# A change to a kernel

A Trainium2 kernel in raw Bass. Each change is traced through the code before it is run; then its result is given, and at the end why.

## The inputs

From the reference program:

~~~python
kernel_name = 'mk_adaln_attn_ffn_d1_seqx_r4_74dc9a'
~~~

The reference program's inputs, by name, type and shape:

~~~text
x: float32 [64, 64, 256]
itok_B_0_15: int32 [64]
itok_B_0_3: int32 [64]
L0_cond_weight: float32 [16, 256, 256]
L0_cond_bias: float32 [16, 256]
L0_attn_Wq: float32 [256, 256]
L0_attn_bq: float32 [256]
L0_attn_Aq: float32 [8, 256]
L0_attn_Bq: float32 [256, 8]
L0_attn_Wk: float32 [256, 256]
L0_attn_bk: float32 [256]
L0_attn_Ak: float32 [8, 256]
L0_attn_Bk: float32 [256, 8]
L0_attn_Wv: float32 [256, 256]
L0_attn_bv: float32 [256]
L0_attn_Av: float32 [8, 256]
L0_attn_Bv: float32 [256, 8]
L0_attn_Wo: float32 [256, 256]
L0_attn_bo: float32 [256]
L0_attn_Ao: float32 [8, 256]
L0_attn_Bo: float32 [256, 8]
L0_attn_rezero: float32 [1]
L0_cond2_lora_A: float32 [4, 16, 256]
L0_cond2_lora_B: float32 [4, 256, 16]
L0_cond2_lang_embed: float32 [4, 256]
L0_ffn_Ws1: float32 [256, 1024]
L0_ffn_bs1: float32 [1024]
L0_ffn_Ws2: float32 [512, 256]
L0_ffn_bs2: float32 [256]
L0_ffn_We1: float32 [12, 256, 1536]
L0_ffn_be1: float32 [12, 1536]
L0_ffn_We2: float32 [12, 768, 256]
L0_ffn_be2: float32 [12, 256]
L0_ffn_Wr: float32 [256, 12]
L0_ffn_br: float32 [12]
~~~

## The kernel

This version passes the check below. Parts that the changes do not touch are left out, as marked.

~~~python
import numpy as np
import concourse.bass as bass
from concourse import mybir
from contextlib import ExitStack
P = 128
B, S, D = 64, 64, 256
H, HD = 16, 16
NCAT, NLANG, RANK, LR = 16, 4, 16, 8
NE, HR, HS = 12, 768, 512
TAU = 1.5
TOK = B * S
NT = TOK // P
KC = D // P
U = 2 * P
NLR = NLANG * RANK
TW = NLR + NLANG + 1
TWP = 72
W_COL, ID_COL = TW, TW + 1
NS = (2 * TOK + NE * (P - 1)) // P
CH = 256
NJ = HR // CH
EW = 2 * HR
E2 = HR // P * D
RING = 5
NEG = -3.0e38
CONST_COLS = dict(ident=P, tri=P, kmask=2, kv=2, count_down=NE, tile_start=NT, slot_tile=NS)
def adaln_attn_moe(nc, args, out):
    f32, bf16, i32, u32 = mybir.dt.float32, mybir.dt.bfloat16, mybir.dt.int32, mybir.dt.uint32
    ALU, ACT, AX = mybir.AluOpType, mybir.ActivationFunctionType, mybir.AxisListType
    ds = bass.ds
# ... lines 31 to 35 left out
    with ctx:
        def sb(name, shape, dt=f32):
            return ctx.enter_context(nc.sbuf_tensor(name, shape, dt))
        def sem(name):
            return ctx.enter_context(nc.semaphore(name))
        x2_dram = nc.dram_tensor("x2_dram", [TOK, D], f32).ap()
        slot_rows = nc.dram_tensor("slot_rows", [NS * P, TWP], f32).ap()
        consts = sb("consts", [P, sum(CONST_COLS.values())])
        col, at = {}, 0
# ... lines 45 to 47 left out
        ident = col["ident"]
        w1m = sb("w1_merged", [P, NE * EW + 2 * HS])
        lrows = sb("token_rows", [P, NT, TWP])
        ltT = sb("token_rows_T", [P, TOK])
# ... lines 52 to 54 left out
        expert_of = sb("expert_of", [1, NS], i32)
        be2_bc = sb("be2_bc", [P, NE * D])
        stage = sb("stage", [P, NJ * 1024])
        bs2_bc = sb("bs2_bc", [P, D])
        arena = sb("arena", [P, NE * E2 + HS // P * D])
        class Cut:
            def __init__(self, tensor):
                self.tensor, self.at = tensor, 0
                self.flat = tensor[:, :] if len(tensor.shape) == 2 else tensor[:, :, :].rearrange("p a b -> p (a b)")
            def __call__(self, *shape, parts=P):
                n = 1
                for s in shape:
                    n *= s
                ap = self.flat[0:parts, self.at:self.at + n]
                self.at += n
                assert self.at <= self.flat.shape[1]
                if len(shape) == 1:
                    return ap
                names = "abcde"[:len(shape)]
                dims = {k: v for k, v in zip(names, shape)}
                return ap.rearrange(f"p ({' '.join(names)}) -> p {' '.join(names)}", **dims)
        cut = Cut(arena)
# ... lines 77 to 118 left out
        cut = Cut(be2_bc)
        r_a, r_b, r_m1, r_m2 = [cut(NT, NE) for _ in range(4)]
        r_max1, r_max2, r_s, r_d = [cut(NT) for _ in range(4)]
        r_n, r_tiles, r_end, r_base, r_one = [cut(NE) for _ in range(5)]
        r_et = cut(NS, NE)
        r_cmp = r_et.rearrange("p t e -> p (t e)")[:, 0:NE * NT].rearrange("p (e t) -> p e t", e=NE)
        r_ef = cut(NS)
        chosen = cut(NT * NE // 2).bitcast(bf16)
        cut = Cut(stage)
        stage_w = [stage[:, j * 1024:(j + 1) * 1024].rearrange("p (c n) -> p c n", c=KC) for j in range(NJ)]
        s_row = [cut(TWP) for _ in range(RING)]
        s_rowT = [cut(P) for _ in range(RING)]
        g_sb = [cut(CH) for _ in range(2)]
        act_sb = [cut(CH) for _ in range(3)]
        y_sb = [cut(D) for _ in range(2)]
        cut = Cut(lrows)
        y_sb += [cut(D) for _ in range(RING - 2)]
        g_sb.append(cut(CH))
        actT_sb = [cut(2, P) for _ in range(3)]
        cut = Cut(stage)
        sh_g = [cut(U) for _ in range(2)]
        sh_aT = [cut(HS // P, U) for _ in range(2)]
        c_x2 = [cut(D) for _ in range(2)]
        ws2 = arena[:, NE * E2:].rearrange("p (k n) -> p k n", n=D)
        ps = ctx.enter_context(nc.psum_tensor("ps", [P, 8, 512], f32))
# ... lines 144 to 158 left out
        d_stage = [sem(f"d_stage{j}") for j in range(NJ)]
        d_w2, d_be2, d_scatter, gate_col = sem("d_w2"), sem("d_be2"), sem("d_scatter"), sem("gate_col")
        merge_ps, merge_sb, r_gap, r_exp, r_chosen, r_rank, r_slots, r_gates, r_done = [sem(n) for n in (
            "merge_ps", "merge_sb", "r_gap", "r_exp", "r_chosen", "r_rank", "r_slots", "r_gates", "r_done")]
        d_row = [sem(f"d_row{s}") for s in range(RING)]
        d_add = sem("d_add")
        (rowT_ps, rowT_sb, h_ps, g_ok, act_ok, actT_ps, actT_ok, y_ps, y_ok) = [sem(n) for n in (
            "rowT_ps", "rowT_sb", "h_ps", "g_ok", "act_ok", "actT_ps", "actT_ok", "y_ps", "y_ok")]
        d_cx = [sem(f"d_cx{s}") for s in range(2)]
        d_out = [sem(f"d_out{s}") for s in range(2)]
        d_dummy, d_ws2 = sem("d_dummy"), sem("d_ws2")
        sh_ps, shg_ok, sha_ok, shy_ps, bs2_ok, comb_ok = [sem(n) for n in (
            "sh_ps", "shg_ok", "sha_ok", "shy_ps", "bs2_ok", "comb_ok")]
        names = "qkvo"
# ... lines 173 to 199 left out
        ALL_SETUP = 16 * len(loads)
# ... lines 201 to 206 left out
        def turn(i, odd):
            return 8 * i + (8 if odd else 16)
        def w1_cols(e, j):
            return ds(e * EW + j * 2 * CH, 2 * CH)
        n_merge = NE * NJ + HS // CH
        block = ctx.enter_context(nc.Block())
        @block.sync
        def _(sp):
# ... lines 215 to 217 left out
            def load_first(j, src):
                for c in range(KC):
                    sp.dma_start(stage_w[j][:, c, :].rearrange("p (g n) -> p g n", g=2),
                                 src[c * P:(c + 1) * P].rearrange("p (g n) -> p g n", g=2)[
                                     :, :, j * CH:(j + 1) * CH]).then_inc(d_stage[j], 16)
            def first_of(e):
                return a["L0_ffn_We1"][ds(e, 1), :, :].rearrange("o d n -> (o d) n")
# ... lines 225 to 241 left out
            def store_x2(i, odd):
                sp.wait_ge(x2_sb, i + 1)
                sp.dma_start(x2_dram[ds(i * P, P), :], x2[int(odd)]).then_inc(d_x2[int(odd)], 16)
# ... lines 245 to 280 left out
            def load_x2(n, v):
                sp.dma_start(c_x2[v], x2_dram[ds(n * P, P), :]).then_inc(d_cx[v], 16)
            def store_out(n, v):
                sp.wait_ge(comb_ok, n + 1)
                sp.dma_start(out_rows[ds(n * P, P), :], c_x2[v]).then_inc(d_out[v], 16)
            def load_second(e):
                src = a["L0_ffn_We2"][ds(e, 1), :, :].rearrange("o (k p) n -> p (o k) n", p=P)
                sp.dma_start(arena[:, ds(e * E2, E2)].rearrange("p (k n) -> p k n", n=D), src).then_inc(d_w2, 16)
            sp.wait_ge(merge_ps, n_merge)
            for v in range(2):
                load_x2(v, v)
            with sp.Fori(0, NE) as e:
# ... lines 293 to 295 left out
                for v in range(2):
                    sp.wait_ge(d_out[v], 16 * e + 16)
                    load_x2(2 * e + (v + 2), v)
            for u in range(NE, NT // 2):
                for v in range(2):
                    store_out(2 * u + v, v)
                if u < NT // 2 - 1:
                    for v in range(2):
                        sp.wait_ge(d_out[v], 16 * u + 16)
                        load_x2(2 * u + 2 + v, v)
            sp.wait_ge(r_done, 1)
            sp.dma_start(be2_bc[:, :], a["L0_ffn_be2"].rearrange("e n -> (e n)").partition_broadcast(P)
                         ).then_inc(d_be2, 16)
            def load_rows(t, s):
                if not (isinstance(t, int) and t < RING):
                    sp.wait_ge(d_add, 16 * t - 16 * (RING - 1))
                sp.dma_start(s_row[s], slot_rows[ds(t * P, P), :]).then_inc(d_row[s], 16)
            sp.wait_ge(d_scatter, 16 * 2 * NT)
            for v in range(2):
                sp.wait_ge(d_out[v], 16 * NT // 2)
            for s in range(RING):
                load_rows(s, s)
            with sp.Fori(1, NS // RING) as q:
                for s in range(RING):
                    load_rows(RING * q + s, s)
        @block.gpsimd
        def _(pool):
            zeros = lrows[:, 0, :]
            nc.gpsimd.memset(lrows[:, :, :], 0.0).then_inc(s_zero, 1)
            for s in range(2):
                nc.gpsimd.memset(vD[s], 0.0).then_inc(s_zero, 1)
            nc.gpsimd.memset(ones_b[:, :], 1.0).then_inc(s_zero, 1)
            nc.gpsimd.memset(trow, 1.0).then_inc(s_zero, 1)
            def residual(i, odd):
                s = int(odd)
                pool.wait_ge(d_x[s], turn(i, odd))
                if not (isinstance(i, int) and i < 2):
                    pool.wait_ge(x2_sb, i - 1)
                nc.gpsimd.tensor_tensor(x_res[s], x_in[s], bo_rz, ALU.add).then_inc(xbo_sb, 1)
            def residual_c(i, odd):
                s = int(odd)
                pool.wait_ge(c_ok, i + 1)
                pool.wait_ge(xbo_sb, i + 1)
                nc.gpsimd.tensor_tensor(x_res[s], x_res[s], c_sb, ALU.add).then_inc(xres_sb, 1)
            def keep(i):
                pool.wait_ge(t_sb, i + 1)
                nc.gpsimd.tensor_copy(lrows[:, ds(i, 1), 0:NLR].rearrange("p o n -> p (o n)"),
                                      trow[:, 0:NLR]).then_inc(kept_t, 1)
                pool.wait_ge(tT_sb, i + 1)
                nc.gpsimd.tensor_copy(ltT[0:TW, ds(i * P, P)], trowT[0:TW, :]).then_inc(kept_tT, 1)
            pool.wait_ge(s_hot, 1)
            residual(0, False)
            residual(1, True)
            residual_c(0, False)
            residual_c(1, True)
            pool.wait_ge(s_zero, 1)
            nc.gpsimd.iota(tok_id[:, :], pattern=[[P, NT + 1]], base=0, channel_multiplier=1).then_inc(s_id, 1)
            pool.wait_ge(s_id, 1)
            nc.gpsimd.tensor_copy(lrows[:, 0, ID_COL:ID_COL + 1].bitcast(i32), tok_id[:, NT:NT + 1]).then_inc(s_id, 1)
            pool.wait_ge(s_id, 2)
            pool.dma_start(slot_rows.rearrange("(t p) n -> p t n", p=P),
                           zeros.unsqueeze(1).to_broadcast([P, NS, TWP])).then_inc(d_zero, 16)
            pool.dma_start(out_rows[TOK:TOK + P, :], lrows[:, :, :].rearrange("p t n -> p (t n)")[:, TWP:TWP + D]
                           ).then_inc(d_dummy, 16)
            pool.wait_ge(d_zero, 16)
            pool.wait_ge(d_dummy, 16)
            nc.gpsimd.tensor_copy(lrows[:, :, ID_COL:ID_COL + 1].rearrange("p t o -> p (t o)").bitcast(i32),
                                  tok_id[:, 0:NT]).then_inc(s_id, 1)
            nc.gpsimd.memset(lrows[:, :, TW - 1:TW], 1.0).then_inc(s_id, 1)
            nc.gpsimd.tensor_copy(lrows[:, :, NLR:NLR + NLANG], lang_hot).then_inc(s_id, 1)
            def tile_steps(i, odd, last=False):
                if not last:
                    residual(i + 1, not odd)
                    residual_c(i + 1, not odd)
                keep(i - 1)
# ... lines 371 to 377 left out
            keep(NT - 1)
            pool.wait_ge(kept_t, NT)
            pool.wait_ge(s_id, 5)
            pool.wait_ge(r_gates, 1)
            for k in range(2):
                pool.wait_ge(r_slots, k + 1)
                nc.gpsimd.tensor_copy(lrows[:, :, W_COL:W_COL + 1].rearrange("p t o -> p (t o)"),
                                      gate[:, k, :]).then_inc(gate_col, 1)
                pool.wait_ge(gate_col, k + 1)
                for i in range(NT):
                    pool.indirect_dma_start(slot_rows, bass.IndirectOffsetOnAxis(slot[:, k, i:i + 1], 0),
                                            lrows[:, i, :], None).then_inc(d_scatter, 16)
                pool.wait_ge(d_scatter, 16 * NT * (k + 1))
            for v in range(2):
                pool.wait_ge(d_out[v], 16 * NT // 2)
            def add_rows(t, s):
                pool.wait_ge(y_ok, t + 1)
                if t > 0:
                    pool.wait_ge(d_add, 16 * t)
                pool.wait_ge(d_dummy, 16)
                pool.indirect_dma_start(out_rows,
                                        bass.IndirectOffsetOnAxis(s_row[s][:, ID_COL:ID_COL + 1].bitcast(u32), 0),
                                        y_sb[s], None, compute_op=ALU.add).then_inc(d_add, 16)
            for t in range(NS):
                add_rows(t, t % RING)
            pool.wait_ge(d_add, 16 * NS)
        @block.scalar
        def _(act):
            copy = nc.scalar.copy
            for dst, src in loads[1::2]:
                with nc.allow_non_contiguous_dma(reason="a few hundred words of biases, embeddings and ids"):
                    act.dma_start(dst, src).then_inc(d_setup, 16)
            def merge_copy(n, dst):
                act.wait_ge(merge_ps, n + 1)
                copy(dst, ps[0:NLR + NLANG, 6, :]).then_inc(merge_sb, 1)
            act.wait_ge(s_sp1, 1)
            copy(aT, ps[:, 0, 0:KC * NLR].rearrange("p (c n) -> p c n", c=KC))
            copy(wr[0:NLR + NLANG, :], ps[0:NLR + NLANG, 0, 256:256 + NE]).then_inc(s_sp1c, 1)
            act.wait_ge(s_sp1, 2)
            nc.scalar.mul(bT, ps[0:LR, 2:4, :].rearrange("p t (n m) -> p (t n) m", m=D), 1.0 / LR).then_inc(s_bT, 1)
            for n in range(4):
                act.wait_ge(s_mrg, n + 1)
                src = ps[:, n, :].rearrange("p (c n) -> p c n", c=KC)
                if n < 3:
                    copy(wm[n], src).then_inc(s_mrgc, 1)
                else:
                    nc.scalar.activation(wm[n], src, ACT.Copy, scale=rz).then_inc(s_mrgc, 1)
            act.wait_ge(s_hot, 1)
            def xT_copy(i):
                act.wait_ge(xT_ps, i + 1)
                copy(xT, ps[:, 5, 0:D].rearrange("p (c n) -> p c n", c=KC)).then_inc(xT_sb, 1)
            def cT_copy(i):
                act.wait_ge(cT_ps, i + 1)
                copy(cT, ps[:, 5, 0:D].rearrange("p (c n) -> p c n", c=KC)).then_inc(cT_sb, 1)
            def q_copy(i):
                act.wait_ge(q_ps, i + 1)
                for m in range(KC):
                    last = nc.scalar.activation(qT[:, m, :], ps[:, 5, D + m * P:D + (m + 1) * P], ACT.Identity,
                                                bias=bq_quarter[:, m:m + 1], scale=0.25)
                last.then_inc(q_sb, 1)
            def exps(i):
                act.wait_ge(shift_sb, i + 1)
                nc.scalar.activation(probs, probs, ACT.Exp).then_inc(prob_sb, 1)
            def pT_copy(i):
                act.wait_ge(pT_ps, 2 * i + 1)
                copy(probsT[:, 0:4, :].rearrange("p a n -> p (a n)"), ps[:, 0, :]).then_inc(pTa_sb, 1)
            def oT_copy(i):
                act.wait_ge(oT_ps, i + 1)
                copy(oT, ps[:, 7, 0:D].rearrange("p (c n) -> p c n", c=KC)).then_inc(oT_sb, 1)
            def x2T_copy(i):
                act.wait_ge(x2T_ps, i + 1)
                copy(x2T, ps[:, 7, 0:D].rearrange("p (c n) -> p c n", c=KC)).then_inc(x2T_sb, 1)
            def tT_copy(i):
                act.wait_ge(tT_ps, i + 1)
                if not isinstance(i, int) or i > 0:
                    act.wait_ge(kept_tT, i)
                copy(trowT[0:TW, :], ps[0:TW, 7, 0:P]).then_inc(tT_sb, 1)
            def expert_cols(e, j):
                return 3 * e + (2 + j), w1m[0:NLR + NLANG, w1_cols(e, j)]
# ... lines 457 to 493 left out
            def shared_gelu(u):
                for c in range(4):
                    act.wait_ge(sh_ps, 4 * u + (c + 1))
                    nc.scalar.activation(sh_g[c % 2], ps[:, 2 * (c % 2) + 1, 0:U], ACT.Gelu).then_inc(shg_ok, 1)
            shared_gelu(0)
            shared_gelu(1)
            act.wait_ge(r_gap, 1)
            nc.scalar.activation(r_d, r_d, ACT.Exp).then_inc(r_exp, 1)
            shared_gelu(2)
            with act.Fori(3, TOK // U) as u:
                shared_gelu(u)
            def gelu(n, j):
                act.wait_ge(h_ps, n + 1)
                nc.scalar.activation(g_sb[j], ps[:, j, CH:2 * CH], ACT.Gelu).then_inc(g_ok, 1)
            def actT_copy(n, j):
                act.wait_ge(actT_ps, n + 1)
                copy(actT_sb[j], ps[:, 3 + j, 0:CH].rearrange("p (c n) -> p c n", c=2)).then_inc(actT_ok, 1)
            gelu(0, 0)
            with act.Fori(0, NS - 1) as t:
                for j in range(NJ):
                    gelu(3 * t + (j + 1), (j + 1) % NJ)
                    actT_copy(3 * t + j, j)
            for j in range(NJ):
                if j < NJ - 1:
                    gelu(3 * (NS - 1) + j + 1, j + 1)
                actT_copy(3 * (NS - 1) + j, j)
        @block.vector
        def _(dve):
            links = [0]
            def link(ins):
                links[0] += 1
                ins.then_inc(chain, 1)
                dve.wait_ge(chain, links[0])
            V = nc.vector
# ... lines 528 to 538 left out
            V.tensor_scalar(bq_quarter, bq_col, 0.25, None, ALU.mult)
            V.tensor_scalar(bo_rz, bo_bc, rz, None, ALU.mult).then_inc(s_hot, 1)
            dve.wait_ge(s_hot, 1)
            def c_add(i, odd):
                s = int(odd)
                dve.wait_ge(c_ps, i + 1)
                dve.wait_ge(d_cb[s], 2 * turn(i, odd))
                if not isinstance(i, int) or i > 0:
                    dve.wait_ge(xres_sb, i)
                V.tensor_tensor(c_sb, ps[:, 5, 0:D], cond_bias[s], ALU.add).then_inc(c_ok, 1)
            def k_spread(i):
                dve.wait_ge(kv_ps, i + 1)
                for m in range(KC):
                    last = V.scalar_tensor_tensor(
                        out=kD[:, m], in0=ps[:, 4, m * P:(m + 1) * P].unsqueeze(1).to_broadcast([P, 2, P]),
                        scalar=bk_col[:, m:m + 1], in1=col["kmask"].unsqueeze(2).to_broadcast([P, 2, P]),
                        op0=ALU.add, op1=ALU.mult)
                last.then_inc(k_sb, 1)
            def v_spread(i, odd):
                for h in range(2):
                    r = slice(h * S, (h + 1) * S)
                    last = V.tensor_tensor(
                        vD[int(odd)][r, :, :, h * HD:(h + 1) * HD],
                        ps[r, 4, D:2 * D].rearrange("p (b h d) -> p b h d", b=2, d=HD),
                        bv_half[r, :].rearrange("p (h d) -> p h d", d=HD).unsqueeze(1).to_broadcast([S, 2, 8, HD]),
                        ALU.add)
                last.then_inc(v_sb, 1)
            scores = ps[:, 0:4, 0:256].rearrange("p g (h k) -> p g h k", k=S)
            def shift(i):
                dve.wait_ge(s_ps, i + 1)
                V.tensor_reduce(smax.rearrange("p (g h) -> p g h", g=4), scores, AX.X, ALU.max).then_inc(max_sb, 1)
                dve.wait_ge(max_sb, i + 1)
                if not isinstance(i, int) or i > 0:
                    dve.wait_ge(pT_ps, 2 * i)
                V.tensor_tensor(probs.rearrange("p (g h k) -> p g h k", g=4, k=S), scores,
                                smax.rearrange("p (g h) -> p g h", g=4).unsqueeze(3).to_broadcast([P, 4, 4, S]),
                                ALU.subtract).then_inc(shift_sb, 1)
            def pT_copy(i):
                dve.wait_ge(pT_ps, 2 * i + 2)
                V.tensor_copy(probsT[:, 4:8, :].rearrange("p a n -> p (a n)"), ps[:, 1, :]).then_inc(pTv_sb, 1)
            o_acc = ps[:, 2, 0:8 * 34].rearrange("p (a n) -> p a n", n=34)
            def normalize(i):
                dve.wait_ge(o_ps, i + 1)
                V.reciprocal(rsum.rearrange("p (a h) -> p a h", h=2), o_acc[:, :, 32:34]).then_inc(rsum_sb, 1)
                dve.wait_ge(rsum_sb, i + 1)
                V.tensor_tensor(onorm.rearrange("p (a h d) -> p a h d", h=2, d=HD),
                                o_acc[:, :, 0:32].rearrange("p a (h d) -> p a h d", h=2),
                                rsum.rearrange("p (a h) -> p a h", h=2).unsqueeze(3).to_broadcast([P, 8, 2, HD]),
                                ALU.mult).then_inc(o_sb, 1)
            def x2_add(i, odd):
                s = int(odd)
                dve.wait_ge(att_ps, i + 1)
                dve.wait_ge(xres_sb, i + 1)
                if not (isinstance(i, int) and i < 2):
                    dve.wait_ge(d_x2[s], turn(i, odd) - 16)
                V.tensor_tensor(x2[s], ps[:, 7, 0:D], x_res[s], ALU.add).then_inc(x2_sb, 1)
            def t_mask(i):
                dve.wait_ge(t_ps, i + 1)
                if not isinstance(i, int) or i > 0:
                    dve.wait_ge(kept_t, i)
                hot = lang_hot[:, ds(i, 1), :].rearrange("p o l -> p (o l)")
                V.tensor_tensor(trow[:, 0:NLR].rearrange("p (l r) -> p l r", l=NLANG),
                                ps[:, 7, 0:NLR].rearrange("p (l r) -> p l r", l=NLANG),
                                hot.unsqueeze(2).to_broadcast([P, NLANG, RANK]), ALU.mult)
                V.tensor_copy(trow[:, NLR:NLR + NLANG], hot).then_inc(t_sb, 1)
            def logit_copy(i):
                dve.wait_ge(lg_ps, i + 1)
                V.tensor_scalar(logits[:, ds(i, 1), :].rearrange("p o n -> p (o n)"), ps[:, 7, 0:NE], 1.0 / TAU, None,
                                ALU.mult).then_inc(lg_sb, 1)
# ... lines 608 to 639 left out
            def over_e(x):
                return x.unsqueeze(2).to_broadcast([P, NT, NE])
            def largest(cur, top, hot):
                link(V.tensor_reduce(top, cur, AX.X, ALU.max))
                link(V.tensor_tensor(r_b, cur, over_e(top), ALU.is_equal))
                link(V.tensor_tensor(r_b, r_b, down, ALU.mult))
                link(V.tensor_reduce(r_s, r_b, AX.X, ALU.max))
                link(V.tensor_tensor(hot, r_b, over_e(r_s), ALU.is_equal))
            def without_first():
                link(V.scalar_tensor_tensor(out=r_a, in0=r_m1, scalar=NEG, in1=logits[:, :, :],
                                            op0=ALU.mult, op1=ALU.add))
            def chosen_experts():
                V.tensor_tensor(chosen.rearrange("p (t e) -> p t e", e=NE), r_m1, r_m2, ALU.add).then_inc(r_chosen, 1)
                V.tensor_tensor(r_d, r_max2, r_max1, ALU.subtract).then_inc(r_gap, 1)
            def expert_bases():
                dve.wait_ge(r_rank, 1)
                link(V.tensor_reduce(r_n, ps[:, 7, 0:NT * NE].rearrange("p (t e) -> p e t", e=NE), AX.X, ALU.add))
                link(V.tensor_tensor(r_cmp, r_n.unsqueeze(2).to_broadcast([P, NE, NT]),
                                     col["tile_start"].unsqueeze(1).to_broadcast([P, NE, NT]), ALU.is_gt))
                link(V.tensor_reduce(r_tiles, r_cmp, AX.X, ALU.add))
                link(V.tensor_scalar(r_one, r_tiles, 0.0, 1.0, ALU.mult, ALU.add))
                link(V.tensor_tensor_scan(r_end, r_one, r_tiles, 0.0, ALU.mult, ALU.add))
                link(V.tensor_tensor(r_base, r_end, r_tiles, ALU.subtract))
            def slot_bases():
                link(V.scalar_tensor_tensor(out=r_a, in0=r_base.unsqueeze(1).to_broadcast([P, NT, NE]),
                                            scalar=float(P), in1=ps[:, 6, 0:NT * NE].rearrange("p (t e) -> p t e", e=NE),
                                            op0=ALU.mult, op1=ALU.add))
            def slots(k, hot):
                link(V.tensor_tensor(r_b, hot, r_a, ALU.mult))
                link(V.tensor_reduce(r_s, r_b, AX.X, ALU.add))
                V.tensor_copy(slot[:, k, :], r_s).then_inc(r_slots, 1)
                dve.wait_ge(r_slots, k + 1)
            def gates():
                dve.wait_ge(r_exp, 1)
                link(V.tensor_scalar(r_s, r_d, 1.0, None, ALU.add))
                link(V.reciprocal(gate[:, 0, :], r_s))
                V.tensor_tensor(gate[:, 1, :], gate[:, 0, :], r_d, ALU.mult).then_inc(r_gates, 1)
            def tile_experts():
                link(V.tensor_tensor(r_et, r_base.unsqueeze(1).to_broadcast([P, NS, NE]),
                                     col["slot_tile"].unsqueeze(2).to_broadcast([P, NS, NE]), ALU.is_le))
                link(V.tensor_reduce(r_ef, r_et, AX.X, ALU.add))
                V.tensor_scalar(expert_of[:, :], r_ef[0:1, :], -1.0, None, ALU.add).then_inc(r_done, 1)
            def sh_multiply(u, half):
                for c in range(4):
                    dve.wait_ge(shg_ok, 4 * u + (c + 1))
                    V.tensor_tensor(sh_aT[half][:, c, :], ps[:, 2 * (c % 2), 0:U], sh_g[c % 2],
                                    ALU.mult).then_inc(sha_ok, 1)
            def combine(u, v, half):
                n = 2 * u + v
                dve.wait_ge(d_cx[v], 16 * u + 16)
                V.tensor_tensor(c_x2[v], c_x2[v], bs2_bc[:, :], ALU.add).then_inc(bs2_ok, 1)
                dve.wait_ge(bs2_ok, n + 1)
                dve.wait_ge(shy_ps, n + 1)
                V.tensor_tensor(c_x2[v], c_x2[v], ps[:, 4 + v, half * D:(half + 1) * D], ALU.add).then_inc(comb_ok, 1)
            dve.wait_ge(lg_sb, NT)
            largest(logits[:, :, :], r_max1, r_m1)
# ... lines 696 to 723 left out
            def shared_two(w, last=False):
                sh_multiply(2 * w + 1, 1)
                for v in range(2):
                    combine(2 * w, v, 0)
                if not last:
                    sh_multiply(2 * w + 2, 0)
                for v in range(2):
                    combine(2 * w + 1, v, 1)
            with dve.Fori(3, TOK // U // 2 - 1) as w:
                shared_two(w)
            shared_two(TOK // U // 2 - 1, last=True)
            def rowT_copy(t, s):
                dve.wait_ge(rowT_ps, t + 1)
                V.tensor_copy(s_rowT[s][0:TW, :], ps[0:TW, 7, 0:P]).then_inc(rowT_sb, 1)
            def multiply(n, j, s):
                dve.wait_ge(g_ok, n + 1)
                V.scalar_tensor_tensor(out=act_sb[j], in0=ps[:, j, 0:CH], scalar=s_row[s][:, W_COL:W_COL + 1],
                                       in1=g_sb[j], op0=ALU.mult, op1=ALU.mult).then_inc(act_ok, 1)
            def add_bias(t, s):
                e = dve.value_load(expert_of[0:1, ds(t, 1)], min_val=0, max_val=NE - 1)
                dve.wait_ge(y_ps, t + 1)
                if not (isinstance(t, int) and t < RING):
                    dve.wait_ge(d_add, 16 * t - 16 * (RING - 1))
                V.scalar_tensor_tensor(out=y_sb[s], in0=be2_bc[:, ds(e * D, D)],
                                       scalar=s_row[s][:, W_COL:W_COL + 1], in1=ps[:, 6, 0:D],
                                       op0=ALU.mult, op1=ALU.add).then_inc(y_ok, 1)
            def routed_tiles(q, first=False, last=False):
                for s in range(RING):
                    t = RING * q + s
                    multiply(3 * t, 0, s)
                    if not (last and s == RING - 1):
                        rowT_copy(t + 1, (s + 1) % RING)
                    multiply(3 * t + 1, 1, s)
                    if not (first and s == 0):
                        add_bias(t - 1, (s - 1) % RING)
                    multiply(3 * t + 2, 2, s)
            dve.wait_ge(d_be2, 16)
            dve.wait_ge(r_done, 1)
            rowT_copy(0, 0)
            routed_tiles(0, first=True)
            with dve.Fori(1, NS // RING - 1) as q:
                routed_tiles(q)
            routed_tiles(NS // RING - 1, last=True)
            add_bias(NS - 1, RING - 1)
        @block.tensor
        def _(pe):
            mm, tr = nc.tensor.matmul, nc.tensor.transpose
            pe.wait_ge(d_setup, ALL_SETUP)
            pe.wait_ge(s_const, 2)
            for c in range(KC):
# ... lines 774 to 795 left out
            def x_transpose(i, odd):
                s = int(odd)
                pe.wait_ge(d_x[s], turn(i, odd))
                if not isinstance(i, int) or i > 0:
                    pe.wait_ge(q_sb, i)
                for c in range(KC):
                    last = tr(ps[:, 5, c * P:(c + 1) * P], x_in[s][:, c * P:(c + 1) * P], ident)
                last.then_inc(xT_ps, 1)
            def condition(i, odd):
                s = int(odd)
                pe.wait_ge(d_cw[s], 2 * turn(i, odd))
                pe.wait_ge(xT_sb, i + 1)
                for b in range(2):
                    for k in range(KC):
                        last = mm(ps[b * S:(b + 1) * S, 5, 0:D], xT[:, k, b * S:(b + 1) * S],
                                  cond_w[s][:, b, k, :], start=(k == 0), stop=(k == KC - 1))
                last.then_inc(c_ps, 1)
            def c_transpose(i):
                pe.wait_ge(c_ok, i + 1)
                for c in range(KC):
                    last = tr(ps[:, 5, c * P:(c + 1) * P], c_sb[:, c * P:(c + 1) * P], ident)
                last.then_inc(cT_ps, 1)
# ... lines 818 to 822 left out
                def transposed(w, bank, at):
                    for m in range(KC):
                        for k in range(KC):
                            last = mm(ps[:, bank, at + m * P:at + (m + 1) * P], wm[w][:, k, m * P:(m + 1) * P], cT[:, k, :],
                                      start=(k == 0), stop=(k == KC - 1))
                    return last
# ... lines 829 to 855 left out
            def prob_transpose(i):
                pe.wait_ge(prob_sb, i + 1)
                for n in range(8):
                    last = tr(ps[:, n // 4, (n % 4) * P:(n % 4 + 1) * P], probs[:, n * P:(n + 1) * P], ident)
                    if n % 4 == 3:
                        last.then_inc(pT_ps, 1)
# ... lines 862 to 873 left out
            def o_transpose(i):
                pe.wait_ge(o_sb, i + 1)
                if not isinstance(i, int) or i > 0:
                    pe.wait_ge(lg_sb, i)
                for c in range(KC):
                    last = tr(ps[:, 7, c * P:(c + 1) * P], onorm[:, c * P:(c + 1) * P], ident)
                last.then_inc(oT_ps, 1)
            def output(i):
                pe.wait_ge(oT_sb, i + 1)
                for k in range(KC):
                    last = mm(ps[:, 7, 0:D], oT[:, k, :], wm[3][:, k, :], start=(k == 0), stop=(k == KC - 1))
                last.then_inc(att_ps, 1)
            def x2_transpose(i, odd):
                pe.wait_ge(x2_sb, i + 1)
                for c in range(KC):
                    last = tr(ps[:, 7, c * P:(c + 1) * P], x2[int(odd)][:, c * P:(c + 1) * P], ident)
                last.then_inc(x2T_ps, 1)
            def low_rank(i):
                pe.wait_ge(x2T_sb, i + 1)
                for c in range(KC):
                    last = mm(ps[:, 7, 0:NLR], x2T[:, c, :], aT[:, c, :], start=(c == 0), stop=(c == KC - 1))
                last.then_inc(t_ps, 1)
            def row_transpose(i):
                pe.wait_ge(t_sb, i + 1)
                tr(ps[0:TW, 7, 0:P], trow[:, 0:TW], ident).then_inc(tT_ps, 1)
            def router(i):
                pe.wait_ge(tT_sb, i + 1)
                mm(ps[:, 7, 0:NE], trowT[0:TW, :], wr[0:TW, :], start=True, stop=True).then_inc(lg_ps, 1)
            def merge(n, j, arrived):
                pe.wait_ge(d_stage[j], arrived)
                if not isinstance(n, int) or n > 0:
                    pe.wait_ge(merge_sb, n)
                for c in range(KC):
                    last = mm(ps[0:NLR + NLANG, 6, :], ba[:, c, :], stage_w[j][:, c, :],
                              start=(c == 0), stop=(c == KC - 1))
                last.then_inc(merge_ps, 1)
# ... lines 910 to 959 left out
            def hidden(u):
                for c in range(4):
                    for g in range(2):
                        at_col = NE * EW + (c // 2) * 2 * CH + g * CH + (c % 2) * P
                        if g == 0 and not (isinstance(u, int) and u == 0 and c < 2):
                            pe.wait_ge(sha_ok, 4 * u + (c - 1))
                        last = mm(ps[:, 2 * (c % 2) + g, 0:U], w1m[0:TW, at_col:at_col + P],
                                  ltT[0:TW, ds(u * U, U)], start=True, stop=True)
                    last.then_inc(sh_ps, 1)
            def shared_out(u, half):
                pe.wait_ge(sha_ok, 4 * u + 4)
                for v in range(2):
                    if not (isinstance(u, int) and u == 0):
                        pe.wait_ge(comb_ok, 2 * u + (v - 1))
                    for k in range(HS // P):
                        last = mm(ps[:, 4 + v, half * D:(half + 1) * D], sh_aT[half][:, k, v * P:(v + 1) * P],
                                  ws2[:, k, :], start=(k == 0), stop=(k == HS // P - 1))
                    last.then_inc(shy_ps, 1)
            def ranks():
                pe.wait_ge(r_chosen, 1)
                n = NT * NE
                mm(ps[:, 6, 0:n], tri_b[:, :], chosen, start=True, stop=False)
                for back in range(1, NT):
                    mm(ps[:, 6, back * NE:n], ones_b[:, :], chosen[:, 0:n - back * NE], start=False,
                       stop=(back == NT - 1))
                mm(ps[:, 7, 0:n], ones_b[:, :], chosen, start=True, stop=True).then_inc(r_rank, 1)
            def shared_two(w, first=False):
                hidden(2 * w + 1)
                shared_out(2 * w, 0)
                hidden(2 * w + 2)
                if first:
                    ranks()
                shared_out(2 * w + 1, 1)
# ... lines 993 to 1002 left out
            shared_out(TOK // U - 1, 1)
            def rows_transpose(t, s, arrived):
                pe.wait_ge(d_row[s], arrived)
                if not isinstance(t, int) or t > 0:
                    pe.wait_ge(rowT_sb, t)
                tr(ps[0:TW, 7, 0:P], s_row[s][:, 0:TW], ident).then_inc(rowT_ps, 1)
            def first_layer(t, s, j, e):
                if j == 0:
                    pe.wait_ge(rowT_sb, t + 1)
                mm(ps[:, j, :], s_rowT[s][0:TW, :], w1m[0:TW, w1_cols(e, j)], start=True, stop=True).then_inc(h_ps, 1)
            def act_transpose(n, j):
                pe.wait_ge(act_ok, n + 1)
                for c in range(2):
                    last = tr(ps[:, 3 + j, c * P:(c + 1) * P], act_sb[j][:, c * P:(c + 1) * P], ident)
                last.then_inc(actT_ps, 1)
            def second_layer(t, j, e):
                pe.wait_ge(actT_ok, 3 * t + (j + 1))
                if j == 0 and (not isinstance(t, int) or t > 0):
                    pe.wait_ge(y_ok, t)
                for c in range(2):
                    last = mm(ps[:, 6, 0:D], actT_sb[j][:, c, :], arena[:, ds(e * E2 + (2 * j + c) * D, D)],
                              start=(j == 0 and c == 0), stop=(j == NJ - 1 and c == 1))
                if j == NJ - 1:
                    last.then_inc(y_ps, 1)
            def expert(t):
                return pe.value_load(expert_of[0:1, ds(t, 1)], min_val=0, max_val=NE - 1)
            def routed_tiles(q, first=False, last=False):
                before, this = None, expert(RING * q)
                for s in range(RING):
                    t = RING * q + s
                    more = not (last and s == RING - 1)
                    if more:
                        rows_transpose(t + 1, (s + 1) % RING, 16 * q + (32 if s == RING - 1 else 16))
                    first_layer(t, s, 2, this)
                    act_transpose(3 * t, 0)
                    if s == 0 and not first:
                        before = expert(t - 1)
                    if before is not None:
                        second_layer(t - 1, 2, before)
                    after = expert(t + 1) if more else None
                    for j in (1, 2):
                        if more:
                            first_layer(t + 1, (s + 1) % RING, j - 1, after)
                        act_transpose(3 * t + j, j)
                        second_layer(t, j - 1, this)
                    before, this = this, after
            pe.wait_ge(d_w2, 16 * NE)
            pe.wait_ge(r_done, 1)
            pe.wait_ge(comb_ok, NT)
            rows_transpose(0, 0, 16)
            e0 = expert(0)
            first_layer(0, 0, 0, e0)
            first_layer(0, 0, 1, e0)
            routed_tiles(0, first=True)
            with pe.Fori(1, NS // RING - 1) as q:
                routed_tiles(q)
            routed_tiles(NS // RING - 1, last=True)
            second_layer(NS - 1, 2, expert(NS - 1))
def shape_constants():
    c = np.zeros((P, sum(CONST_COLS.values())), np.float32)
    at, p = 0, np.arange(P)
    cols = {
        "ident": np.eye(P), "tri": (p[:, None] < p[None, :]),
        "kmask": ((p[:, None] % 32) // HD == np.arange(2)[None, :]),
        "kv": (p[:, None] // S == np.arange(2)[None, :]),
        "count_down": np.broadcast_to(NE - np.arange(NE), (P, NE)),
        "tile_start": np.broadcast_to(P * np.arange(NT), (P, NT)),
        "slot_tile": np.broadcast_to(np.arange(NS), (P, NS)),
    }
    for name, n in CONST_COLS.items():
        c[:, at:at + n] = cols[name]
        at += n
    ali = np.zeros((2, P + H * S), np.float32)
    ali[0, :P] = 1.0
    ali[1, :P] = p % S
    slopes = np.array([0.5 ** (m * 8 + g * 2 + h) for g in range(4) for m in range(2) for h in range(2)])
    ali[0, P:] = (slopes[:, None] * np.arange(S)[None, :]).reshape(-1)
    ali[1, P:] = np.repeat(-slopes, S)
    return c, ali
_INS = ['x', 'itok_B_0_15', 'itok_B_0_3', 'L0_cond_weight', 'L0_cond_bias', 'L0_attn_Wq', 'L0_attn_bq', 'L0_attn_Aq',
# ... lines 1083 to 1086 left out
def kernel(**inputs):
# ... lines 1088 to 1094 left out
    for name, arr in given.items():
        arrays[f"in_{name}_dram"] = arr
        args[name] = nc.dram_tensor(f"in_{name}_dram", arr.shape, mybir.dt.from_np(arr.dtype),
                                    kind="ExternalInput").ap()
    out = nc.dram_tensor("out_0_dram", (TOK + P, D), mybir.dt.float32, kind="ExternalOutput").ap()
# ... lines 1100 to 1103 left out
~~~

## The check

Each version is built for the chip and then run in the instruction-level simulator with its race detector on. The run must end, and the outputs must be finite and agree with the reference within bounds. A version can fail by a data race, a semaphore race, a deadlock, NaN or inf, wrong values, a read of memory that it has not written, or a refusal by the build. The simulator fills memory that was never written with NaN and refuses most reads of bytes that still belong to an earlier tile. The race detector takes semaphore waits and drains, with what follows from them, as order. Queue order serves between TensorE's matmuls and transposes, except in the row-tile case below; on another engine it does not order a compute instruction's write after an earlier compute instruction's read, whatever the distance. It also counts as data races, when nothing orders them, two engines on one PSUM bank and 32-partition quadrant, reads included; two matmuls from different row tiles of one tiling mode into one bank and quadrant; and two Pool instructions in which different Q7 cores both read or both write the same 16 partitions, the cores being counted from each operand's start partition. A wait on an engine's compute instruction covers its earlier compute instructions. Most reads of SBUF or PSUM bytes last written under another tensor's name are refused, padding included.

## Change 1, to the kernel above

~~~diff
--- before.py
+++ after.py
@@ -21,7 +21,8 @@
 NJ = HR // CH
 EW = 2 * HR
 E2 = HR // P * D
-RING = 5
+RING = 6
+YR = 3
 NEG = -3.0e38
 CONST_COLS = dict(ident=P, tri=P, kmask=2, kv=2, count_down=NE, tile_start=NT, slot_tile=NS)
 def adaln_attn_moe(nc, args, out):
@@ -124,17 +125,17 @@
         r_cmp = r_et.rearrange("p t e -> p (t e)")[:, 0:NE * NT].rearrange("p (e t) -> p e t", e=NE)
         r_ef = cut(NS)
         chosen = cut(NT * NE // 2).bitcast(bf16)
+        stage_w = [stage[:, j * 1024:(j + 1) * 1024].rearrange("p (c n) -> p c n", c=KC) for j in range(NJ)]
         cut = Cut(stage)
-        stage_w = [stage[:, j * 1024:(j + 1) * 1024].rearrange("p (c n) -> p c n", c=KC) for j in range(NJ)]
+        g_sb = [cut(CH) for _ in range(NJ)]
+        actT_sb = [cut(2, P) for _ in range(NJ)]
+        y_sb = [cut(D) for _ in range(YR)]
+        cut = Cut(lrows)
         s_row = [cut(TWP) for _ in range(RING)]
-        s_rowT = [cut(P) for _ in range(RING)]
-        g_sb = [cut(CH) for _ in range(2)]
-        act_sb = [cut(CH) for _ in range(3)]
-        y_sb = [cut(D) for _ in range(2)]
-        cut = Cut(lrows)
-        y_sb += [cut(D) for _ in range(RING - 2)]
-        g_sb.append(cut(CH))
-        actT_sb = [cut(2, P) for _ in range(3)]
+        s_rowT = [cut(P) for _ in range(2)]
+        cut = Cut(ltT)
+        w1x = [cut(EW, parts=TW) for _ in range(2)]
+        gated_be2 = [cut(D) for _ in range(2)]
         cut = Cut(stage)
         sh_g = [cut(U) for _ in range(2)]
         sh_aT = [cut(HS // P, U) for _ in range(2)]
@@ -162,8 +163,8 @@
             "merge_ps", "merge_sb", "r_gap", "r_exp", "r_chosen", "r_rank", "r_slots", "r_gates", "r_done")]
         d_row = [sem(f"d_row{s}") for s in range(RING)]
         d_add = sem("d_add")
-        (rowT_ps, rowT_sb, h_ps, g_ok, act_ok, actT_ps, actT_ok, y_ps, y_ok) = [sem(n) for n in (
-            "rowT_ps", "rowT_sb", "h_ps", "g_ok", "act_ok", "actT_ps", "actT_ok", "y_ps", "y_ok")]
+        (w1x_ok, rowT_ps, rowT_sb, h_ps, g_ok, act_ok, gb_ok, y_ps, y_ok) = [sem(n) for n in (
+            "w1x_ok", "rowT_ps", "rowT_sb", "h_ps", "g_ok", "act_ok", "gb_ok", "y_ps", "y_ok")]
         d_cx = [sem(f"d_cx{s}") for s in range(2)]
         d_out = [sem(f"d_out{s}") for s in range(2)]
         d_dummy, d_ws2 = sem("d_dummy"), sem("d_ws2")
@@ -303,21 +304,22 @@
                     for v in range(2):
                         sp.wait_ge(d_out[v], 16 * u + 16)
                         load_x2(2 * u + 2 + v, v)
-            sp.wait_ge(r_done, 1)
-            sp.dma_start(be2_bc[:, :], a["L0_ffn_be2"].rearrange("e n -> (e n)").partition_broadcast(P)
-                         ).then_inc(d_be2, 16)
+                if u == NT // 2 - 3:
+                    sp.wait_ge(r_done, 1)
+                    sp.dma_start(be2_bc[:, :], a["L0_ffn_be2"].rearrange("e n -> (e n)").partition_broadcast(P)
+                                 ).then_inc(d_be2, 16)
             def load_rows(t, s):
                 if not (isinstance(t, int) and t < RING):
                     sp.wait_ge(d_add, 16 * t - 16 * (RING - 1))
                 sp.dma_start(s_row[s], slot_rows[ds(t * P, P), :]).then_inc(d_row[s], 16)
             sp.wait_ge(d_scatter, 16 * 2 * NT)
-            for v in range(2):
-                sp.wait_ge(d_out[v], 16 * NT // 2)
             for s in range(RING):
                 load_rows(s, s)
             with sp.Fori(1, NS // RING) as q:
                 for s in range(RING):
                     load_rows(RING * q + s, s)
+            for s in range(NS % RING):
+                load_rows(NS - NS % RING + s, s)
         @block.gpsimd
         def _(pool):
             zeros = lrows[:, 0, :]
@@ -388,8 +390,6 @@
                     pool.indirect_dma_start(slot_rows, bass.IndirectOffsetOnAxis(slot[:, k, i:i + 1], 0),
                                             lrows[:, i, :], None).then_inc(d_scatter, 16)
                 pool.wait_ge(d_scatter, 16 * NT * (k + 1))
-            for v in range(2):
-                pool.wait_ge(d_out[v], 16 * NT // 2)
             def add_rows(t, s):
                 pool.wait_ge(y_ok, t + 1)
                 if t > 0:
@@ -397,8 +397,21 @@
                 pool.wait_ge(d_dummy, 16)
                 pool.indirect_dma_start(out_rows,
                                         bass.IndirectOffsetOnAxis(s_row[s][:, ID_COL:ID_COL + 1].bitcast(u32), 0),
-                                        y_sb[s], None, compute_op=ALU.add).then_inc(d_add, 16)
+                                        y_sb[t % YR], None, compute_op=ALU.add).then_inc(d_add, 16)
+            def copy_first(t):
+                e = pool.value_load(expert_of[0:1, t:t + 1], min_val=0, max_val=NE - 1)
+                if t >= 2:
+                    pool.wait_ge(h_ps, 3 * t - 3)
+                nc.gpsimd.tensor_copy(w1x[t % 2], w1m[0:TW, ds(e * EW, EW)]).then_inc(w1x_ok, 1)
+            pool.wait_ge(r_done, 1)
+            pool.wait_ge(sh_ps, 4 * (TOK // U))
+            copy_first(0)
+            copy_first(1)
+            for v in range(2):
+                pool.wait_ge(d_out[v], 16 * NT // 2)
             for t in range(NS):
+                if t + 2 < NS:
+                    copy_first(t + 2)
                 add_rows(t, t % RING)
             pool.wait_ge(d_add, 16 * NS)
         @block.scalar
@@ -502,21 +515,13 @@
             shared_gelu(2)
             with act.Fori(3, TOK // U) as u:
                 shared_gelu(u)
-            def gelu(n, j):
-                act.wait_ge(h_ps, n + 1)
-                nc.scalar.activation(g_sb[j], ps[:, j, CH:2 * CH], ACT.Gelu).then_inc(g_ok, 1)
-            def actT_copy(n, j):
-                act.wait_ge(actT_ps, n + 1)
-                copy(actT_sb[j], ps[:, 3 + j, 0:CH].rearrange("p (c n) -> p c n", c=2)).then_inc(actT_ok, 1)
-            gelu(0, 0)
-            with act.Fori(0, NS - 1) as t:
+            def gelus(t):
                 for j in range(NJ):
-                    gelu(3 * t + (j + 1), (j + 1) % NJ)
-                    actT_copy(3 * t + j, j)
-            for j in range(NJ):
-                if j < NJ - 1:
-                    gelu(3 * (NS - 1) + j + 1, j + 1)
-                actT_copy(3 * (NS - 1) + j, j)
+                    act.wait_ge(h_ps, 3 * t + (j + 1))
+                    nc.scalar.activation(g_sb[j], ps[:, j, CH:2 * CH], ACT.Gelu).then_inc(g_ok, 1)
+            gelus(0)
+            with act.Fori(1, NS) as t:
+                gelus(t)
         @block.vector
         def _(dve):
             links = [0]
@@ -734,37 +739,42 @@
             shared_two(TOK // U // 2 - 1, last=True)
             def rowT_copy(t, s):
                 dve.wait_ge(rowT_ps, t + 1)
-                V.tensor_copy(s_rowT[s][0:TW, :], ps[0:TW, 7, 0:P]).then_inc(rowT_sb, 1)
-            def multiply(n, j, s):
+                V.tensor_copy(s_rowT[s % 2][0:TW, :], ps[0:TW, 7, 0:P]).then_inc(rowT_sb, 1)
+            def multiply(n, j):
                 dve.wait_ge(g_ok, n + 1)
-                V.scalar_tensor_tensor(out=act_sb[j], in0=ps[:, j, 0:CH], scalar=s_row[s][:, W_COL:W_COL + 1],
-                                       in1=g_sb[j], op0=ALU.mult, op1=ALU.mult).then_inc(act_ok, 1)
+                V.tensor_tensor(actT_sb[j].rearrange("p c n -> p (c n)"), ps[:, j, 0:CH], g_sb[j],
+                                ALU.mult).then_inc(act_ok, 1)
+            def gate_bias(t, s):
+                e = dve.value_load(expert_of[0:1, ds(t, 1)], min_val=0, max_val=NE - 1)
+                V.tensor_scalar(gated_be2[s % 2], be2_bc[:, ds(e * D, D)], s_row[s][:, W_COL:W_COL + 1], None,
+                                ALU.mult).then_inc(gb_ok, 1)
             def add_bias(t, s):
-                e = dve.value_load(expert_of[0:1, ds(t, 1)], min_val=0, max_val=NE - 1)
                 dve.wait_ge(y_ps, t + 1)
-                if not (isinstance(t, int) and t < RING):
-                    dve.wait_ge(d_add, 16 * t - 16 * (RING - 1))
-                V.scalar_tensor_tensor(out=y_sb[s], in0=be2_bc[:, ds(e * D, D)],
-                                       scalar=s_row[s][:, W_COL:W_COL + 1], in1=ps[:, 6, 0:D],
+                dve.wait_ge(gb_ok, t + 1)
+                if not (isinstance(t, int) and t < YR):
+                    dve.wait_ge(d_add, 16 * t - 16 * (YR - 1))
+                V.scalar_tensor_tensor(out=y_sb[s % YR], in0=ps[:, 3 + s % 2, 0:D],
+                                       scalar=s_row[s][:, W_COL:W_COL + 1], in1=gated_be2[s % 2],
                                        op0=ALU.mult, op1=ALU.add).then_inc(y_ok, 1)
             def routed_tiles(q, first=False, last=False):
-                for s in range(RING):
+                for s in range(NS % RING if last else RING):
                     t = RING * q + s
-                    multiply(3 * t, 0, s)
-                    if not (last and s == RING - 1):
+                    multiply(3 * t, 0)
+                    if not (last and s == NS % RING - 1):
                         rowT_copy(t + 1, (s + 1) % RING)
-                    multiply(3 * t + 1, 1, s)
+                    multiply(3 * t + 1, 1)
                     if not (first and s == 0):
                         add_bias(t - 1, (s - 1) % RING)
-                    multiply(3 * t + 2, 2, s)
-            dve.wait_ge(d_be2, 16)
+                    gate_bias(t, s)
+                    multiply(3 * t + 2, 2)
             dve.wait_ge(r_done, 1)
             rowT_copy(0, 0)
+            dve.wait_ge(d_be2, 16)
             routed_tiles(0, first=True)
-            with dve.Fori(1, NS // RING - 1) as q:
+            with dve.Fori(1, NS // RING) as q:
                 routed_tiles(q)
-            routed_tiles(NS // RING - 1, last=True)
-            add_bias(NS - 1, RING - 1)
+            routed_tiles(NS // RING, last=True)
+            add_bias(NS - 1, (NS - 1) % RING)
         @block.tensor
         def _(pe):
             mm, tr = nc.tensor.matmul, nc.tensor.transpose
@@ -1006,58 +1016,49 @@
                 if not isinstance(t, int) or t > 0:
                     pe.wait_ge(rowT_sb, t)
                 tr(ps[0:TW, 7, 0:P], s_row[s][:, 0:TW], ident).then_inc(rowT_ps, 1)
-            def first_layer(t, s, j, e):
+            def first_layer(t, s, j):
                 if j == 0:
                     pe.wait_ge(rowT_sb, t + 1)
-                mm(ps[:, j, :], s_rowT[s][0:TW, :], w1m[0:TW, w1_cols(e, j)], start=True, stop=True).then_inc(h_ps, 1)
-            def act_transpose(n, j):
-                pe.wait_ge(act_ok, n + 1)
+                    pe.wait_ge(w1x_ok, t + 1)
+                for g in range(2):
+                    for c in range(2):
+                        at = g * CH + c * P
+                        last = mm(ps[:, j, at:at + P], w1x[s % 2][:, j * 2 * CH + at:j * 2 * CH + at + P],
+                                  s_rowT[s % 2][0:TW, :], start=True, stop=True)
+                last.then_inc(h_ps, 1)
+            def second_layer(t, s, j, e):
+                pe.wait_ge(act_ok, 3 * t + (j + 1))
+                if j == 0 and not (isinstance(t, int) and t < 2):
+                    pe.wait_ge(y_ok, t - 1)
                 for c in range(2):
-                    last = tr(ps[:, 3 + j, c * P:(c + 1) * P], act_sb[j][:, c * P:(c + 1) * P], ident)
-                last.then_inc(actT_ps, 1)
-            def second_layer(t, j, e):
-                pe.wait_ge(actT_ok, 3 * t + (j + 1))
-                if j == 0 and (not isinstance(t, int) or t > 0):
-                    pe.wait_ge(y_ok, t)
-                for c in range(2):
-                    last = mm(ps[:, 6, 0:D], actT_sb[j][:, c, :], arena[:, ds(e * E2 + (2 * j + c) * D, D)],
+                    last = mm(ps[:, 3 + s % 2, 0:D], actT_sb[j][:, c, :], arena[:, ds(e * E2 + (2 * j + c) * D, D)],
                               start=(j == 0 and c == 0), stop=(j == NJ - 1 and c == 1))
                 if j == NJ - 1:
                     last.then_inc(y_ps, 1)
             def expert(t):
                 return pe.value_load(expert_of[0:1, ds(t, 1)], min_val=0, max_val=NE - 1)
-            def routed_tiles(q, first=False, last=False):
-                before, this = None, expert(RING * q)
-                for s in range(RING):
+            def routed_tiles(q, last=False):
+                for s in range(NS % RING if last else RING):
                     t = RING * q + s
-                    more = not (last and s == RING - 1)
+                    after, more = (s + 1) % RING, not (last and s == NS % RING - 1)
                     if more:
-                        rows_transpose(t + 1, (s + 1) % RING, 16 * q + (32 if s == RING - 1 else 16))
-                    first_layer(t, s, 2, this)
-                    act_transpose(3 * t, 0)
-                    if s == 0 and not first:
-                        before = expert(t - 1)
-                    if before is not None:
-                        second_layer(t - 1, 2, before)
-                    after = expert(t + 1) if more else None
-                    for j in (1, 2):
-                        if more:
-                            first_layer(t + 1, (s + 1) % RING, j - 1, after)
-                        act_transpose(3 * t + j, j)
-                        second_layer(t, j - 1, this)
-                    before, this = this, after
+                        rows_transpose(t + 1, after, 16 * q + (32 if after == 0 else 16))
+                    first_layer(t, s, 2)
+                    e = expert(t)
+                    for j in range(NJ):
+                        second_layer(t, s, j, e)
+                        if j < NJ - 1 and more:
+                            first_layer(t + 1, after, j)
             pe.wait_ge(d_w2, 16 * NE)
             pe.wait_ge(r_done, 1)
             pe.wait_ge(comb_ok, NT)
             rows_transpose(0, 0, 16)
-            e0 = expert(0)
-            first_layer(0, 0, 0, e0)
-            first_layer(0, 0, 1, e0)
-            routed_tiles(0, first=True)
-            with pe.Fori(1, NS // RING - 1) as q:
+            first_layer(0, 0, 0)
+            first_layer(0, 0, 1)
+            routed_tiles(0)
+            with pe.Fori(1, NS // RING) as q:
                 routed_tiles(q)
-            routed_tiles(NS // RING - 1, last=True)
-            second_layer(NS - 1, 2, expert(NS - 1))
+            routed_tiles(NS // RING, last=True)
 def shape_constants():
     c = np.zeros((P, sum(CONST_COLS.values())), np.float32)
     at, p = 0, np.arange(P)
~~~

### Trace

1. The hunks, in order.
- RING 5 to 6; new YR = 3.
- Cuts: g_sb, actT_sb and y_sb in `stage`; s_row and two s_rowT in `lrows`; w1x and gated_be2 in `ltT`; act_sb goes.
- Semaphores w1x_ok and gb_ok arrive; actT_ps and actT_ok go.
- SP: the be2 load moves to u = 13, the d_out waits before load_rows go, a tail of NS % RING loads comes.
- Pool: copy_first into w1x; the d_out wait moves; y_sb[t % YR].
- ACT: only gelus remain, no transposed copy.
- DVE: ungated multiply, new gate_bias, add_bias out of bank 3 + s % 2.
- PE: first_layer emits transposed hidden values, second_layer uses banks 3 and 4, no act_transpose.

2. Sizes. NS = 9716 // 128 = 75, so 12 full rings and 3 tiles over. `stage` has 3072 words: g_sb 0–767, actT_sb 768–1535, y_sb 1536–2303. `lrows` has 2304 words: 432 + 256 used. `ltT` has 4096: w1x 3072 + gated_be2 512. stage_w slices `stage` directly, so its move has no effect. All fit, and no allocation grows.

3. Do the removed SP waits on d_out expose c_x2? The shared phase puts sh_g at 0–511, sh_aT at 512–2559 and c_x2 at 2560–3071. The new stage buffers end at 2303, so an outstanding output store reads nothing they touch. s_row now lies in `lrows`, last read by the scatters; `sp.wait_ge(d_scatter, 16 * 2 * NT)` is the full count of 64 DMAs. The adds to out_rows still follow Pool's `d_out` waits at 256 each.

4. The be2 load overwrites routing scratch. At u = 13 SP has waited comb_ok up to 28, and r_done. The DVE lines 696–723 are left out, but they stand before `dve.Fori(3, ...)`, whose combines supply those counts, so all routing work is covered. PE's reads of `chosen` are behind r_rank and ACT's exponent behind r_exp, both waited on by DVE. r_done comes from that earlier code too, so no cycle arises.

5. Is `ltT` free when Pool writes w1x? `pool.wait_ge(sh_ps, 4 * (TOK // U))` asks for 64; hidden increments 4 times in each of 16 u, so 64 is the last read. For w1m, PE's last hidden waits on sha_ok, DVE on shg_ok, and ACT's gelu follows its merge copies; the copies are therefore covered. The copy is fp32, SBUF to SBUF, starting at partition 0 on both sides; its column range ends at 18432 of 19456.

6. Reuse of w1x. PE issues first_layer in order 3t + j. copy_first(t) waits h_ps ≥ 3t − 3: for t = 2, 3, all of tile 0; for t = 74, 219, tiles 0 to 72. PE waits w1x_ok ≥ t + 1 at j = 0. Both directions are closed.

7. Row counts. Loads run 0–5, then q = 1..11 for 6–71, then 72–74 in slots 0–2. Tile t waits d_add ≥ 16(t − 5), which is tile t − 6 added. rows_transpose for t + 1 waits 16q + 16, or 32 when after is 0: at q = 11, s = 5 that is 208 = 16·13, the 13th load of slot 0. At q = 12, slots 1 and 2 also want 208. Correct.

8. s_rowT has only two buffers. DVE writes the one for t + 1 after rowT_ps ≥ t + 2; that transpose follows first_layer(t − 1, 2) on PE, the last reader of that buffer. Ring 6 is even, so s % 2 equals t % 2. Likewise 6 is divisible by 3, so DVE's y_sb[s % YR] and Pool's y_sb[t % YR] agree, including tile 74 (slot 2, index 2).

9. PSUM banks 0–2. first_layer(t + 1, j) for j = 0, 1 follows second_layer(t, j), which waited act_ok 3t + j + 1; that multiply waited g_ok. For j = 2, second_layer(t − 1, 2) stands before it. Thus ACT's and DVE's reads end before PE rewrites. Four start matmuls share a bank: the Trainium skill on PSUM says first_mm clears bits and not data, and none of these accumulates further, so earlier columns survive.

10. Banks 3 and 4. second_layer(t, 0) waits y_ok ≥ t − 1, so add_bias(t − 2) has read the bank. Tiles 0 and 1 are covered by comb_ok ≥ 32, behind which stand the shared gelus on bank 3 and combines on bank 4. One accumulation group is open per bank.

11. actT_sb[j] and g_sb[j] are rewritten at tile t after h_ps 3t + j + 1, and that first_layer follows second_layer(t − 1, j), which read actT_sb and had waited for the multiply that read g_sb. Closed for j = 0, 1, 2.

12. gated_be2: gate_bias(t) overwrites what add_bias(t − 2) read on the same engine, where queue order does not serve. Between them add_bias(t − 1) executes `dve.wait_ge(gb_ok, t + 1)` with its own tile, so gb_ok ≥ t; gate_bias(t − 1) was issued after add_bias(t − 2), and its completion covers it. The read after write is closed by the same wait in add_bias(t). y_sb waits d_add ≥ 16(t − 2), tile t − 3 added.

13. Values. w1x columns j·512 + g·256 + c·128 follow the merged (g n) layout; output partitions are features 256j + 128c + p, and the matching W2 chunk is 2j + c. y·gate + gate·be2 equals the old gated sum. Unused slots hold zero rows or zero gates. The operand forms have at most one PSUM input.

14. Deadlock? PE trip 0 needs w1x_ok 2, given before any add. In trip t, first_layer(t + 1, 0) needs copy_first(t + 1), which follows add_rows(t − 2) on Pool; that needs y_ok t − 1, made in DVE trip t − 1 from y_ps t − 1. PE trip t − 2 supplied that. copy_first(t + 2) needs h_ps 3t + 3, issued early in PE trip t. No loop closes. Pool unrolls 75 value loads; the printed lines show no register limit.

15. Nothing found fails. The riskiest new access is the gated_be2 overwrite, closed by the gb_ok wait inside add_bias(t − 1); next is the w1x overwrite, closed by h_ps 3t − 3. The forecast is a pass, with the unseen setup lines as the remaining doubt.

Verdict before the run: it passes the check (chance of passing: 86 in 100).

### Result

The version passed the check.

## Why change 1 passed

A near version failed with a data race:

~~~text
PsumBankConflict: PSUM bank conflict (core 0): PE WRITE(ps) and the earlier Activation READ(ps) both use PSUM bank 1, partitions 0-31, and nothing orders them: the earlier instruction is Activation instruction #418 and engine PE is only synchronized with Activation instructions through #417.
Prior Instruction I-3348 : ACT Activation wait:S[h_ps]>=2 out=[dt.float32@stage_set+256:[[3072, 128], [1, 256]]] in=[dt.float32@ps_set+768:[[4096, 128], [1, 256]], 0, 1, 0] func=ActivationFunctionType.Gelu  update:S[g_ok]++1
[cut]
~~~

From that version to this one:

~~~diff
--- before.py
+++ after.py
@@ -1038,6 +1038,5 @@
             def expert(t):
                 return pe.value_load(expert_of[0:1, ds(t, 1)], min_val=0, max_val=NE - 1)
-            def routed_tiles(q, first=False, last=False):
-                before = None
+            def routed_tiles(q, last=False):
                 for s in range(NS % RING if last else RING):
                     t = RING * q + s
@@ -1046,15 +1045,9 @@
                         rows_transpose(t + 1, after, 16 * q + (32 if after == 0 else 16))
                     first_layer(t, s, 2)
-                    if s == 0 and not first:
-                        before = expert(t - 1)
-                    if before is not None:
-                        second_layer(t - 1, (s - 1) % RING, 2, before)
-                    this = expert(t)
-                    for j in (1, 2):
-                        if more:
-                            first_layer(t + 1, after, j - 1)
-                        second_layer(t, s, j - 1, this)
-                    before = this
-                return before
+                    e = expert(t)
+                    for j in range(NJ):
+                        second_layer(t, s, j, e)
+                        if j < NJ - 1 and more:
+                            first_layer(t + 1, after, j)
             pe.wait_ge(d_w2, 16 * NE)
             pe.wait_ge(r_done, 1)
@@ -1063,9 +1056,8 @@
             first_layer(0, 0, 0)
             first_layer(0, 0, 1)
-            routed_tiles(0, first=True)
+            routed_tiles(0)
             with pe.Fori(1, NS // RING) as q:
                 routed_tiles(q)
-            e_last = routed_tiles(NS // RING, last=True)
-            second_layer(NS - 1, (NS - 1) % RING, 2, e_last)
+            routed_tiles(NS // RING, last=True)
 def shape_constants():
     c = np.zeros((P, sum(CONST_COLS.values())), np.float32)
~~~

The riskiest point is PE rewriting the hidden-value banks 0–2 while ACT's gelu or DVE's multiply may still read them. In this version `first_layer(t + 1, after, j)` comes after `second_layer(t, s, j, e)`, whose `pe.wait_ge(act_ok, 3 * t + (j + 1))` follows the multiply of that bank. That multiply waited on `g_ok`, so both readers are done. Bank 2 is covered by `second_layer(t - 1, 2)` at the end of the trip before.

The near version issued `first_layer(t + 1, after, j - 1)` before `second_layer(t, s, j - 1, this)`. Before `first_layer(1, 1)` PE had then waited only for act_ok 1, which covers the first gelu (through #417). The message names the second: Activation #418, waiting h_ps ≥ 2, reading ps+768, bank 1. Bank 0 was still covered there, because `rowT_copy(1)` follows `multiply(0, 0)` on DVE. Bank 2 was exposed too: `first_layer(t, s, 2)` stood before `second_layer(t - 1, ..., 2, ...)` (not run).

In the original kernel `act_transpose(n, j)` carried the act_ok wait in that place. The deciding rule is in the message, and the Trainium skill on PSUM agrees: two engines may not share a bank and quadrant unordered.

On a chip. No chip run of this version is shown, and a pass in the simulator leaves that open.

The trace in hindsight. The forecast was right. Step 9 decided it: `first_layer(t + 1, j)` for j = 0, 1 follows `second_layer(t, j)`, and for j = 2 `second_layer(t − 1, 2)` stands before. That is the order the near version lacked. Recounted and correct: 75 = 12·6 + 3 tiles, stage use to 2303, h_ps 219 at t = 74, the row count 208, the gb_ok wait in step 12 and the order of waits in step 14. Steps 4 and 5 rested partly on left-out lines (696–723 and 457–493) for the routing and merge order. The pass settles, for the simulator, the `be2_bc` reload, the w1m read and the 75 Pool value loads.

To carry over. When transposes that carried a wait are removed and the TensorE issue order changes, check for each rewritten PSUM bank that a wait covering that bank's own ACT and DVE readers stands earlier on TensorE; a wait for the result of a bank that those engines read earlier does not cover them.
